# Rescheduling the router's softmax and top-2 steps and the GpSimd expert accumulation in a hand-synchronised audio-tower kernel

A Trainium2 kernel in raw Bass, reviewed for correctness before it was run.

## The reference

~~~python
import numpy as np
import jax
import jax.numpy as jnp
def _softmax(x, axis=-1):
    return jax.nn.softmax(x, axis=axis)
def _gelu(x):
    return jax.nn.gelu(x, approximate=True)
def _silu(x):
    return jax.nn.silu(x)
def _sigmoid(x):
    return jax.nn.sigmoid(x)
def _layernorm(x, axis=-1, eps=1e-05):
    m = jnp.mean(x, axis=axis, keepdims=True)
    v = jnp.var(x, axis=axis, keepdims=True)
    return (x - m) / jnp.sqrt(v + eps)
def _scatter_add(tgt, idx, src, axis=0):
    return tgt.at[idx].add(src)
def _segment_sum(src, seg, n):
    return jax.ops.segment_sum(src, seg, n)
kernel_name = 'mk_audio_tower_d1_tok_audfeat512_r4_164f15'
def setup_inputs(seed: int=0):
    np.random.seed(seed)
    _w = jnp.asarray
    def _rec_inputs():
        import jax
        import jax.numpy as jnp
        _rk = jax.random.key(seed)
        x = 7.22013e-05 + 1.00017 * jax.random.normal(jax.random.fold_in(_rk, 1), (64, 512, 128), jnp.float32)
        return x
    x = _rec_inputs()
    def _L0_tok_setup():
        import jax, jax.numpy as jnp
        import numpy as np
        PATCH_SIZES = [8, 16, 32]
        STRIDE_RATIO = 0.5
        CTX = 512
        NUM_FEATURES = 128
        D_MODEL = 128
        BATCH = 32
        def _n_patches(p):
            s = max(1, int(p * STRIDE_RATIO))
            return (CTX - p) // s + 1
        def _extract_patches(x, patch_size, stride):
            n = (x.shape[1] - patch_size) // stride + 1
            idx = jnp.arange(n)[:, None] * stride + jnp.arange(patch_size)[None, :]
            w = x[:, idx, :]
            return w.reshape(x.shape[0], n, patch_size * x.shape[2])
        def _forward(x, W0, b0, pos0, W1, b1, pos1, W2, b2, pos2, scale_emb):
            params = [(W0, b0, pos0), (W1, b1, pos1), (W2, b2, pos2)]
            outs = []
            for i, (p, (W, b, pos)) in enumerate(zip(PATCH_SIZES, params)):
                s = max(1, int(p * STRIDE_RATIO))
                pt = _extract_patches(x, p, s)
                y = jnp.einsum('bnk,dk->bnd', pt, W) + b
                n = pt.shape[1]
                y = y + pos[:, :n, :] + scale_emb[i]
                outs.append(y)
            return jnp.concatenate(outs, axis=1)
        key = jax.random.key(seed)
        ks = jax.random.split(key, 12)
        inp = {'x': jax.random.normal(ks[0], (BATCH, CTX, NUM_FEATURES), dtype=jnp.float32)}
        for i, p in enumerate(PATCH_SIZES):
            k_in = p * NUM_FEATURES
            n = _n_patches(p)
            inp[f'W{i}'] = jax.random.normal(ks[1 + 3 * i], (D_MODEL, k_in), dtype=jnp.float32) / np.sqrt(k_in)
            inp[f'b{i}'] = jax.random.normal(ks[2 + 3 * i], (D_MODEL,), dtype=jnp.float32) / np.sqrt(k_in)
            inp[f'pos{i}'] = 0.02 * jax.random.normal(ks[3 + 3 * i], (1, n, D_MODEL), dtype=jnp.float32)
        inp['scale_emb'] = jax.random.normal(ks[10], (len(PATCH_SIZES), D_MODEL), dtype=jnp.float32)
        return inp
    _L0_tok_all = _L0_tok_setup()
    _L0_tok_in = {k: v for k, v in _L0_tok_all.items() if k in ('W0', 'b0', 'pos0', 'W1', 'b1', 'pos1', 'W2', 'b2', 'pos2', 'scale_emb')}
    del _L0_tok_all
    def _L0_attn_setup():
        import jax, jax.numpy as jnp
        import numpy as np
        HEADS = 8
        DIM_HEAD = 64
        SCALE = DIM_HEAD ** (-0.5)
        DIM = 128
        INNER = HEADS * DIM_HEAD
        def sparsemax(z):
            n = z.shape[-1]
            z_sorted = jnp.flip(jnp.sort(z, axis=-1), axis=-1)
            cssv = jnp.cumsum(z_sorted, axis=-1)
            r = jnp.arange(1, n + 1, dtype=z.dtype)
            support = 1.0 + r * z_sorted > cssv
            k = jnp.sum(support, axis=-1, keepdims=True)
            tau = (jnp.take_along_axis(cssv, k - 1, axis=-1) - 1.0) / k.astype(z.dtype)
            return jnp.maximum(z - tau, 0.0)
        key = jax.random.key(seed)
        k1, k2, k3, k4 = jax.random.split(key, 4)
        B, N = (2, 512)
        x = jax.random.normal(k1, (B, N, DIM), dtype=jnp.float32)
        W_qkv = jax.random.normal(k2, (DIM, 3 * INNER), dtype=jnp.float32) * DIM ** (-0.5)
        W_out = jax.random.normal(k3, (INNER, DIM), dtype=jnp.float32) * INNER ** (-0.5)
        b_out = jax.random.normal(k4, (DIM,), dtype=jnp.float32) * 0.02
        return {'x': x, 'W_qkv': W_qkv, 'W_out': W_out, 'b_out': b_out}
    _L0_attn_all = _L0_attn_setup()
    _L0_attn_in = {k: v for k, v in _L0_attn_all.items() if k in ('W_qkv', 'W_out', 'b_out')}
    del _L0_attn_all
    def _L0_ffn_setup():
        import jax, jax.numpy as jnp
        import numpy as np
        B, S, D, F, E, NS, K = (2, 512, 128, 512, 8, 2, 2)
        key = jax.random.key(seed)
        ks = jax.random.split(key, 6)
        scale = 0.02
        def p(k, shape):
            return jax.random.normal(k, shape, jnp.float32) * scale
        return {'x': jax.random.normal(ks[0], (B, S, D), jnp.float32), 'gate_w': p(ks[1], (E, D)), 'gate_b': jnp.zeros((E,), jnp.float32), 'sw1': p(ks[2], (NS, F, D)), 'sb1': jnp.zeros((NS, F), jnp.float32), 'sw2': p(ks[3], (NS, D, F)), 'sb2': jnp.zeros((NS, D), jnp.float32), 'rw1': p(ks[4], (E, F, D)), 'rb1': jnp.zeros((E, F), jnp.float32), 'rw2': p(ks[5], (E, D, F)), 'rb2': jnp.zeros((E, D), jnp.float32)}
    _L0_ffn_all = _L0_ffn_setup()
    _L0_ffn_in = {k: v for k, v in _L0_ffn_all.items() if k in ('gate_w', 'gate_b', 'sw1', 'sb1', 'sw2', 'sb2', 'rw1', 'rb1', 'rw2', 'rb2')}
    del _L0_ffn_all
    return {'x': x, 'L0_tok_W0': _L0_tok_in['W0'], 'L0_tok_b0': _L0_tok_in['b0'], 'L0_tok_pos0': _L0_tok_in['pos0'], 'L0_tok_W1': _L0_tok_in['W1'], 'L0_tok_b1': _L0_tok_in['b1'], 'L0_tok_pos1': _L0_tok_in['pos1'], 'L0_tok_W2': _L0_tok_in['W2'], 'L0_tok_b2': _L0_tok_in['b2'], 'L0_tok_pos2': _L0_tok_in['pos2'], 'L0_tok_scale_emb': _L0_tok_in['scale_emb'], 'L0_attn_W_qkv': _L0_attn_in['W_qkv'], 'L0_attn_W_out': _L0_attn_in['W_out'], 'L0_attn_b_out': _L0_attn_in['b_out'], 'L0_ffn_gate_w': _L0_ffn_in['gate_w'], 'L0_ffn_gate_b': _L0_ffn_in['gate_b'], 'L0_ffn_sw1': _L0_ffn_in['sw1'], 'L0_ffn_sb1': _L0_ffn_in['sb1'], 'L0_ffn_sw2': _L0_ffn_in['sw2'], 'L0_ffn_sb2': _L0_ffn_in['sb2'], 'L0_ffn_rw1': _L0_ffn_in['rw1'], 'L0_ffn_rb1': _L0_ffn_in['rb1'], 'L0_ffn_rw2': _L0_ffn_in['rw2'], 'L0_ffn_rb2': _L0_ffn_in['rb2']}
def reference(x, L0_tok_W0, L0_tok_b0, L0_tok_pos0, L0_tok_W1, L0_tok_b1, L0_tok_pos1, L0_tok_W2, L0_tok_b2, L0_tok_pos2, L0_tok_scale_emb, L0_attn_W_qkv, L0_attn_W_out, L0_attn_b_out, L0_ffn_gate_w, L0_ffn_gate_b, L0_ffn_sw1, L0_ffn_sb1, L0_ffn_sw2, L0_ffn_sb2, L0_ffn_rw1, L0_ffn_rb1, L0_ffn_rw2, L0_ffn_rb2):
    import jax
    import jax.numpy as jnp
    def _L0_tok_ref(x, W0, b0, pos0, W1, b1, pos1, W2, b2, pos2, scale_emb):
        import jax, jax.numpy as jnp
        import numpy as np
        PATCH_SIZES = [8, 16, 32]
        STRIDE_RATIO = 0.5
        CTX = 512
        NUM_FEATURES = 128
        D_MODEL = 128
        BATCH = 32
        def _n_patches(p):
            s = max(1, int(p * STRIDE_RATIO))
            return (CTX - p) // s + 1
        def _extract_patches(x, patch_size, stride):
            n = (x.shape[1] - patch_size) // stride + 1
            idx = jnp.arange(n)[:, None] * stride + jnp.arange(patch_size)[None, :]
            w = x[:, idx, :]
            return w.reshape(x.shape[0], n, patch_size * x.shape[2])
        def _forward(x, W0, b0, pos0, W1, b1, pos1, W2, b2, pos2, scale_emb):
            params = [(W0, b0, pos0), (W1, b1, pos1), (W2, b2, pos2)]
            outs = []
            for i, (p, (W, b, pos)) in enumerate(zip(PATCH_SIZES, params)):
                s = max(1, int(p * STRIDE_RATIO))
                pt = _extract_patches(x, p, s)
                y = jnp.einsum('bnk,dk->bnd', pt, W) + b
                n = pt.shape[1]
                y = y + pos[:, :n, :] + scale_emb[i]
                outs.append(y)
            return jnp.concatenate(outs, axis=1)
        return _forward(x, W0, b0, pos0, W1, b1, pos1, W2, b2, pos2, scale_emb)
    def _L0_attn_ref(x, W_qkv, W_out, b_out):
        import jax, jax.numpy as jnp
        import numpy as np
        HEADS = 8
        DIM_HEAD = 64
        SCALE = DIM_HEAD ** (-0.5)
        DIM = 128
        INNER = HEADS * DIM_HEAD
        def sparsemax(z):
            n = z.shape[-1]
            z_sorted = jnp.flip(jnp.sort(z, axis=-1), axis=-1)
            cssv = jnp.cumsum(z_sorted, axis=-1)
            r = jnp.arange(1, n + 1, dtype=z.dtype)
            support = 1.0 + r * z_sorted > cssv
            k = jnp.sum(support, axis=-1, keepdims=True)
            tau = (jnp.take_along_axis(cssv, k - 1, axis=-1) - 1.0) / k.astype(z.dtype)
            return jnp.maximum(z - tau, 0.0)
        B, N, _ = x.shape
        qkv = x @ W_qkv
        q, k, v = jnp.split(qkv, 3, axis=-1)
        def to_heads(t):
            return t.reshape(B, N, HEADS, DIM_HEAD).transpose(0, 2, 1, 3)
        q, k, v = (to_heads(q), to_heads(k), to_heads(v))
        sim = jnp.einsum('bhid,bhjd->bhij', q, k) * SCALE
        attn = sparsemax(sim)
        out = jnp.einsum('bhij,bhjd->bhid', attn, v)
        out = out.transpose(0, 2, 1, 3).reshape(B, N, INNER)
        return out @ W_out + b_out
    def _L0_ffn_ref(x, gate_w, gate_b, sw1, sb1, sw2, sb2, rw1, rb1, rw2, rb2):
        import jax, jax.numpy as jnp
        import numpy as np
        B, S, D, F, E, NS, K = (2, 512, 128, 512, 8, 2, 2)
        b, s, d = x.shape
        t = x.reshape(-1, d)
        T = t.shape[0]
        hs = jax.nn.gelu(jnp.einsum('td,nfd->ntf', t, sw1) + sb1[:, None, :], approximate=False)
        shared = jnp.einsum('ntf,ndf->td', hs, sw2) + sb2.sum(axis=0)
        logits = t @ gate_w.T + gate_b
        probs = jax.nn.softmax(logits, axis=-1)
        top_v, top_i = jax.lax.top_k(probs, K)
        cw = jnp.zeros_like(probs).at[jnp.arange(T)[:, None], top_i].add(top_v)
        hr = jax.nn.gelu(jnp.einsum('td,efd->etf', t, rw1) + rb1[:, None, :], approximate=False)
        oe = jnp.einsum('etf,edf->etd', hr, rw2) + rb2[:, None, :]
        routed = jnp.einsum('etd,te->td', oe, cw)
        return (shared + routed).reshape(b, s, d)
    h = _L0_tok_ref(x, L0_tok_W0, L0_tok_b0, L0_tok_pos0, L0_tok_W1, L0_tok_b1, L0_tok_pos1, L0_tok_W2, L0_tok_b2, L0_tok_pos2, L0_tok_scale_emb)
    h = h + _L0_attn_ref(_layernorm(h, axis=-1), L0_attn_W_qkv, L0_attn_W_out, L0_attn_b_out)
    h = h + _L0_ffn_ref(_layernorm(h, axis=-1), L0_ffn_gate_w, L0_ffn_gate_b, L0_ffn_sw1, L0_ffn_sb1, L0_ffn_sw2, L0_ffn_sb2, L0_ffn_rw1, L0_ffn_rb1, L0_ffn_rw2, L0_ffn_rb2)
    return h
_drawn_inputs = setup_inputs
def setup_inputs(seed=0):
    import zlib
    import numpy as np
    out = dict(_drawn_inputs(seed))
    spreads = {'L0_ffn_gate_b': (0.0, 0.695),
     'L0_ffn_sb1': (0.0, 0.385),
     'L0_ffn_sb2': (0.0, 0.1),
     'L0_ffn_rb1': (0.0, 0.8),
     'L0_ffn_rb2': (0.0, 0.501)}
    factors = {'L0_tok_pos0': 3.926,
     'L0_tok_b1': 3.579,
     'L0_tok_pos1': 4.493,
     'L0_tok_b2': 7.552,
     'L0_tok_pos2': 6.045,
     'L0_attn_b_out': 4.539,
     'L0_ffn_gate_w': 3.972,
     'L0_ffn_rw1': 7.121,
     'L0_ffn_rw2': 6.394}
    for name, (base, spread) in spreads.items():
        noise = np.random.default_rng([zlib.crc32(name.encode()), seed]).standard_normal(out[name].shape)
        drawn = base * np.exp(spread * noise) if base else spread * noise
        out[name] = jnp.asarray(drawn.astype(out[name].dtype))
    for name, factor in factors.items():
        out[name] = (out[name] * factor).astype(out[name].dtype)
    return out
~~~

## The kernel before

This version passed the check below.

Parts that the change does not touch are left out, as marked.

~~~python
from contextlib import ExitStack
import concourse.bass as bass
from concourse import mybir
F32 = mybir.dt.float32
F32R = mybir.dt.float32r
I32 = mybir.dt.int32
ACT = mybir.ActivationFunctionType
ALU = mybir.AluOpType
AX = mybir.AxisListType
P = 128
PATCH = (8, 16, 32)
CTX = 512
NTOK = tuple((CTX - p) // (p // 2) + 1 for p in PATCH)
TOFF = (0, NTOK[0], NTOK[0] + NTOK[1])
T = sum(NTOK)
TP = T + 1
NB = 2
NT = NB * TP
IC = TP // 2
NI = (IC, T - IC)
BATCH = 64
G = BATCH // NB
HEADS, DH = 8, 64
HALF = HEADS // 2 * P
NEXP, NSH = 8, 2
FF = 512
FB = FF // P
BLOCKS = (NSH + NEXP) * FB
EPS = 1e-5
NEG = -3.0e38
XR, XM = 4, CTX // 4 + 4
XB = XR * XM
SB = 8
STEPS = BATCH // SB
CW = 2 * XB
WCH = 1024
LAG = 3
SLOTS = BLOCKS + LAG
UNITS = NB * HEADS
NEWTON = 24
def head_of(u):
    return u // 4, (u // 2) % 2, u % 2
def unit_at(s, first):
    return (s - first) // 2 if (s - first) % 2 == 0 and 0 <= (s - first) // 2 < UNITS else None
def scores_at(s):
    return unit_at(s, -1) if s > 3 else {0: 1, 2: 2}.get(s)
SCORES0_AT, ATTENTION0_AT = 38, 40
def attention_at(s):
    return unit_at(s, 1)
def transposes_at(s):
    return unit_at(s, 2)
def values_at(s):
    return unit_at(s, 4) if s > 5 else 0 if s == 5 else None
ACT_ROUNDS = (1, 3)
OUT_AT = 35
SHARED = {1: [("logits", 0, "f")], 7: [("cwT", 0, "f")],
          5: [("q", 2, "h")], 6: [("k", 2, "h")], 14: [("q", 3, "h")], 16: [("k", 3, "h")],
          10: [("mean", 0, "n")], 12: [("var", 0, "n")], 18: [("spread", 0, "n")],
          20: [("v", (0, 0, 0), "n")], 22: [("q", 0, "n")], 24: [("v", (0, 1, 0), "n")],
          25: [("k", 0, "n")], 26: [("v", (1, 0, 0), "n")], 28: [("v", (1, 1, 0), "n")],
          30: [("q", 1, "n")], 32: [("k", 1, "n")],
          34: [("v", (0, 0, 1), "n")], 36: [("mean2", 0, "h")], 37: [("v", (0, 1, 1), "n")],
          40: [("v", (1, 0, 1), "n")], 42: [("v", (1, 1, 1), "n")]}
for _e in range(NEXP):
    SHARED.setdefault(9 + 4 * _e if _e else 11, []).append(("cwB", _e, "f"))
EXP_AT, SOFTMAX_AT, TOP2_AT = 4, 5, 6
SQUARE1_AT, SQUARE2_AT = 11, 37
LN2 = {38: "var", 40: "spread"}
N_SHARED = {k: sum(x[2] == k for v in SHARED.values() for x in v) for k in "fhn"}
class Body:
    def __init__(self, f, h, n, nf, nh, nn, g, i=None):
        self.f, self.h, self.n = f, h, n
        self.nf, self.nh, self.nn = nf, nh, nn
        self.g, self.i = g, i
    def at(self, count, f=0, h=0, n=0):
        static = self.nf * f + self.nh * h + self.nn * n + count
        if self.i is None:
            return static
        return self.i * (f * self.f + h * self.h + n * self.n) + static
    def shared(self):
        k = 0
        for s in sorted(SHARED):
            for what, arg, part in SHARED[s]:
                if getattr_part(self, part):
                    yield s, k, what, arg, part
                    k += 1
def getattr_part(body, part):
    return {"f": body.f, "h": body.h, "n": body.n}[part]
def wait(eng, sem, value):
    if not isinstance(value, int) or value > 0:
        eng.wait_ge(sem, value)
def attention_and_experts(nc, run, newton):
    pass
def build(nc, xT, w0T, w1T, w2T, posT, b0, b1, b2, seT, wqkT, wvT, woutT, b_out,
          gateT, gate_b, ew, eb1, sb2T, rb2, out):
    hs = nc.dram_tensor("h_scratch", (G, P, NT), F32, kind="Internal").ap()
    with ExitStack() as keep:
        def sbuf(name, shape, dt=F32, ctx=keep):
            return ctx.enter_context(nc.sbuf_tensor(name, shape, dt))
        def sem(name):
            return keep.enter_context(nc.semaphore(name))
        banks = [keep.enter_context(nc.psum_tensor(f"bank{i}", [P, 512], F32)) for i in range(8)]
        wqk_hi, wqk_lo = sbuf("wqk_hi", [P, 1024], F32R), sbuf("wqk_lo", [P, 1024], F32R)
        wvo_hi, wvo_lo = sbuf("wvo_hi", [P, 1024], F32R), sbuf("wvo_lo", [P, 1024], F32R)
        gate_hi, gate_lo = sbuf("gate_hi", [P, NEXP], F32R), sbuf("gate_lo", [P, NEXP], F32R)
        gate_raw = sbuf("gate_raw", [P, NEXP])
        rb2_raw = sbuf("rb2_raw", [NEXP, P])
        rb2_hi, rb2_lo = sbuf("rb2_hi", [NEXP, P], F32R), sbuf("rb2_lo", [NEXP, P], F32R)
        gb = sbuf("gb", [P, NEXP])
        bo = sbuf("bo", [P, 1])
        up_bias = sbuf("up_bias", [P, BLOCKS])
        sb2 = sbuf("sb2", [P, NSH])
        sb2_sum = sbuf("sb2_sum", [P, 1])
        ident = sbuf("ident", [P, P])
        id8 = sbuf("id8", [NEXP, NEXP], F32R)
        mean_w = sbuf("mean_w", [P, P])
        later = sbuf("later", [IC, NEXP * NEXP])
        e_index = sbuf("e_index", [IC, 4 * NEXP])
        rinv = sbuf("rinv", [IC, 32])
        seg = sbuf("seg", [IC, 32])
        mhalf = sbuf("mhalf", [IC, 4])
        worst = sbuf("worst", [IC, 2])
        flag = sbuf("flag", [1, 1], I32)
        with ExitStack() as first:
            def sb1(name, shape, dt=F32):
                return sbuf(name, shape, dt, first)
            wcols = (PATCH[0] * P, PATCH[1] * P, PATCH[2] * P)
            w_hi = [sb1(f"w{i}_hi", [P, n], F32R) for i, n in enumerate(wcols)]
            w_lo = [sb1(f"w{i}_lo", [P, n], F32R) for i, n in enumerate(wcols)]
            x_hi = [sb1(f"x_hi{i}", [P, SB * XB], F32R) for i in range(2)]
            x_lo = [sb1(f"x_lo{i}", [P, SB * XB], F32R) for i in range(2)]
            raw = [sb1(f"raw{i}", [P, CW]) for i in range(2)]
            stage = [sb1(f"stage{i}", [P, SB, TP]) for i in range(2)]
            table = sb1("table", [P, T])
            bvec, svec = sb1("bvec", [P, 3]), sb1("svec", [P, 3])
            wv_raw, wo_raw = sb1("wv_raw", [DH, 1024]), sb1("wo_raw", [DH, 1024])
            small = sem("small_loaded")
            memset_done = sem("memset_done")
            raw_loaded = [sem("raw_loaded0"), sem("raw_loaded1")]
            hi_done = sem("hi_done")
            lo_done = sem("lo_done")
            const_done = sem("const_done")
            fold_done = sem("fold_done")
            fold_hi = sem("fold_hi")
            fold_lo = sem("fold_lo")
            emb_done = sem("emb_done")
            emb_out = sem("emb_out")
            h_stored = [sem("h_stored0"), sem("h_stored1")]
            chunks = [("w", 0, 0)] + [("x", 0, q) for q in range(4)] + [("w", 1, 0), ("w", 1, 1)]
            chunks += [("w", 2, q) for q in range(4)] + [("qk", 0, 0)]
            FIRSTC = len(chunks)
            def chunk_no(k, q):
                return q + 1 if isinstance(k, int) and k == 0 else (k - 1) * 4 + FIRSTC + q
            def loads(sp, k, seq):
                for c, par, before, src, n in seq:
                    wait(sp, lo_done, c - 1)
                    sp.dma_start(raw[par][:, 0:n], src).then_inc(raw_loaded[par], 16)
            def x_chunks(k):
                assert FIRSTC % 2 == 0
                for q in range(4):
                    c = chunk_no(k, q)
                    yield c, q % 2, c, (k, q)
            def loaded_value(c, par):
                return (c - par) * 8 + 16
            with nc.Block() as block:
                @block.sync
                def _(sp):
                    sp.dma_start(wv_raw[:], wvT).then_inc(small, 16)
                    sp.dma_start(wo_raw[:], woutT).then_inc(small, 16)
                    for c, (kind, a, q) in enumerate(chunks):
                        wait(sp, lo_done, c - 1)
                        src = {"w": (w0T, w1T, w2T)[a][:, q * WCH:(q + 1) * WCH] if kind == "w" else None,
                               "x": xT[q], "qk": wqkT}[kind]
                        n = CW if kind == "x" else WCH
                        sp.dma_start(raw[c % 2][:, 0:n], src).then_inc(raw_loaded[c % 2], 16)
                    def step(k, par):
                        for q in range(4):
                            c = chunk_no(k + 1, q)
                            sp.wait_ge(lo_done, c - 1)
                            sp.dma_start(raw[q % 2][:, :], xT[(k + 1) * 4 + q]).then_inc(raw_loaded[q % 2], 16)
                        store(k, par)
                    def store(k, par):
                        sp.wait_ge(emb_out, k * 4 + 4)
                        sp.dma_start(hs[bass.ds(k * 4, 4)].rearrange("g p (b t) -> p g b t", b=NB),
                                     stage[par][:].rearrange("p (g b) t -> p g b t", b=NB)).then_inc(h_stored[par], 16)
                    step(0, 0)
                    with sp.Fori(0, (STEPS - 2) // 2) as i:
                        step(i * 2 + 1, 1)
                        step(i * 2 + 2, 0)
                    store(STEPS - 1, 1)
                    for par in range(2):
                        sp.wait_ge(h_stored[par], 16 * STEPS // 2)
                @block.gpsimd
                def _(pool):
                    nc.gpsimd.memset(ident[:], 0.0)
                    nc.gpsimd.memset(later[:], 0.0)
                    nc.gpsimd.memset(mean_w[:], 1.0 / P)
                    nc.gpsimd.memset(seg[:], 1.0)
                    nc.gpsimd.memset(mhalf[:], -0.5)
                    nc.gpsimd.memset(worst[:], 0.0)
                    for r in range(16):
                        nc.gpsimd.memset(rinv[:, r:r + 17:16], 1.0 / (r + 1))
                    for e in range(NEXP):
                        nc.gpsimd.memset(e_index[:, e:e + 3 * NEXP + 1:NEXP], float(e))
                    for par in range(2):
                        nc.gpsimd.memset(stage[par][:, :, T:TP], 0.0)
                    pool.drain()
                    nc.gpsimd.memset(seg[:, 0:17:16], 0.0)
                    for first_e in range(1, NEXP):
                        nc.gpsimd.memset(later[:, first_e * NEXP:first_e * NEXP + first_e], 1.0)
                    nc.gpsimd.affine_select(out=ident[:], in_=ident[:], compare_op=ALU.not_equal, fill=1.0,
                                            base=0, pattern=[[-1, P]], channel_multiplier=1)
                    pool.drain()
                    nc.gpsimd.memset(flag[:], 0).then_inc(memset_done, 1)
                @block.scalar
                def _(act):
                    for dst, src in ((gate_raw, gateT), (rb2_raw, rb2), (bo, b_out), (up_bias, eb1),
                                     (sb2, sb2T), (table, posT), (svec, seT)):
                        act.dma_start(dst[:], src).then_inc(small, 16)
                    for s, b in enumerate((b0, b1, b2)):
                        act.dma_start(bvec[:, s:s + 1], b).then_inc(small, 16)
                    act.dma_start(gb[:], gate_b.partition_broadcast(P)).then_inc(small, 16)
                    for half in range(2):
                        act.wait_ge(fold_done, half + 1)
                        nc.scalar.activation(wvo_hi[:, half * HALF:(half + 1) * HALF], banks[half][:],
                                             ACT.Copy).then_inc(fold_hi, 1)
                    for c, (kind, a, q) in enumerate(chunks):
                        act.wait_ge(raw_loaded[c % 2], loaded_value(c, c % 2))
                        dst = (x_hi[0][:, q * CW:(q + 1) * CW] if kind == "x" else wqk_hi[:] if kind == "qk"
                               else w_hi[a][:, q * WCH:(q + 1) * WCH])
                        n = CW if kind == "x" else WCH
                        nc.scalar.activation(dst, raw[c % 2][:, 0:n], ACT.Copy).then_inc(hi_done, 1)
                    def step(k, par):
                        if not isinstance(k, int) or k >= 2:
                            act.wait_ge(emb_done, k * 4 - 4)
                        for q in range(4):
# ... lines 237 to 343 left out
        with ExitStack() as second:
            def sb2_(name, shape, dt=F32):
                return sbuf(name, shape, dt, second)
            NE = (NSH + NEXP)
# ... lines 348 to 426 left out
            HAS_HI = ("q", "k", "v", "cwT")
# ... lines 428 to 430 left out
            N_HI = hi_uses(None)
# ... lines 432 to 657 left out
            def act_body(act, body, newton):
                for s in range(SLOTS):
                    if loads_weights(body) and s % 4 == 3 and s // 4 < NE:
                        act_weights(act, s // 4)
                    if body.f and s < BLOCKS:
                        wait(act, g_lo_done, body.at(s - 1, f=BLOCKS))
                        act.wait_ge(up_done, body.at(s + 1, f=BLOCKS))
                        nc.scalar.activation(g_raw[s % 2], up[:, 0:NT], ACT.Gelu,
                                             bias=up_bias[:, s:s + 1]).then_inc(gelu_done, 1)
                    if body.f and s == EXP_AT:
                        act.wait_ge(lg_done, body.at(1, f=1))
                        nc.scalar.activation(ex[:], lg[:], ACT.Exp).then_inc(ex_done, 1)
# ... lines 670 to 725 left out
                    nc.vector.tensor_tensor(lg[:], lg[:], lmax[:].unsqueeze(2).broadcast_to([IC, 4, NEXP]),
                                            ALU.subtract).then_inc(lg_done, 1)
                elif what == "mean":
                    dve.wait_ge(sh_done, done)
                    nc.vector.tensor_tensor(xc[:], h_next[:], sh[:, 0:NT], ALU.subtract).then_inc(ln1_xc, 1)
                    nc.vector.drain().then_inc(sh_free[sh_bank(body, k)], 1)
                elif what == "mean2":
                    dve.wait_ge(sh_done, done)
                    nc.vector.tensor_tensor(xc[:], h2[:], sh[:, 0:NT], ALU.subtract).then_inc(ln2_xc, 1)
                    nc.vector.drain().then_inc(sh_free[sh_bank(body, k)], 1)
                elif what == "var":
                    dve.wait_ge(sh_done, done)
                    nc.vector.tensor_scalar(ve[:], sh[0:IC, 0:4], EPS, None, ALU.add).then_inc(ln1_ve, 1)
                    nc.vector.drain().then_inc(sh_free[sh_bank(body, k)], 1)
                elif what == "spread":
                    dve.wait_ge(sh_done, done)
                    nc.vector.tensor_tensor(xc[:], xc[:], sh[:, 0:NT], ALU.mult)
                    dve.drain()
                    nc.vector.tensor_copy(x1_hi[:], xc[:])
                    dve.drain()
                    nc.vector.tensor_tensor(x1_lo[:], xc[:], x1_hi[:].bitcast(F32), ALU.subtract).then_inc(sh_free[sh_bank(body, k)], 1)
            def softmax(dve, body):
                dve.wait_ge(ex_done, body.at(1, f=1))
                nc.vector.tensor_reduce(lsum[:], ex[:], AX.X, ALU.add)
                dve.drain()
                nc.vector.reciprocal(lrec[:], lsum[:])
                dve.drain()
                nc.vector.tensor_tensor(pr[:], ex[:], lrec[:].unsqueeze(2).broadcast_to([IC, 4, NEXP]),
                                        ALU.mult)
                dve.drain()
                nc.vector.tensor_tensor(bigger[:].rearrange("p c (i e) -> p c i e", i=NEXP),
                                        pr[:].unsqueeze(3).broadcast_to([IC, 4, NEXP, NEXP]),
                                        pr[:].unsqueeze(2).broadcast_to([IC, 4, NEXP, NEXP]),
                                        ALU.is_gt).then_inc(bigger_done, 1)
            def top2(dve, body):
                dve.wait_ge(pairs_done, body.at(1, f=1))
                nc.vector.tensor_reduce(s_col[:], pairs[:].rearrange("p c (i e) -> p c e i", i=NEXP), AX.X, ALU.add)
                nc.vector.tensor_reduce(s_row[:], pairs[:].rearrange("p c (i e) -> p c i e", i=NEXP), AX.X, ALU.add)
                dve.drain()
                nc.vector.tensor_tensor(rank[:], s_col[:], s_row[:], ALU.subtract)
                dve.drain()
                nc.vector.tensor_tensor(rank[:], rank[:], e_index[:].rearrange("p (c e) -> p c e", c=4), ALU.add)
                dve.drain()
                nc.vector.scalar_tensor_tensor(out=cw[:], in0=rank[:], scalar=1.5, in1=pr[:],
                                               op0=ALU.is_lt, op1=ALU.mult).then_inc(cw_done, 1)
            def threshold(dve, u, newton, count):
                zu, cd = z[u % 2], cand[u % 2]
                def own(n):
                    dve.wait_ge(z_read, count(3 * u + n, 3 * UNITS))
                wait(dve, over_done, count(u - 1, UNITS))
                dve.wait_ge(z_done, count(u + 1, UNITS))
                dve.nop(nofuse=True)
                for c in range(2):
                    nc.vector.max(cd[0:NI[c], c, 0:8], zu[0:NI[c], c * TP:c * TP + T])
                dve.drain()
                for c in range(2):
                    nc.vector.match_replace(z_rest[c][0:NI[c], :], cd[0:NI[c], c, 0:8],
                                            zu[0:NI[c], c * TP:c * TP + T], NEG)
                dve.drain()
                for c in range(2):
                    last = nc.vector.max(cd[0:NI[c], c, 8:16], z_rest[c][0:NI[c], :])
                last.then_inc(z_read, 1)
                own(1)
                nc.vector.tensor_tensor_scan(sums[:], seg[:], cd[:].rearrange("p c r -> p (c r)"), 0.0,
                                             ALU.mult, ALU.add).then_inc(z_read, 1)
                own(2)
                nc.vector.scalar_tensor_tensor(out=taus[:], in0=sums[:], scalar=-1.0, in1=rinv[:],
                                               op0=ALU.add, op1=ALU.mult).then_inc(z_read, 1)
                own(3)
                i = nc.vector.tensor_reduce(ntau[u % 2][:], taus[:].rearrange("p (c r) -> p c r", c=2), AX.X, ALU.max,
                                            negate=True)
                if newton:
                    dve.drain()
                    with dve.Fori(0, NEWTON) as _:
                        for c in range(2):
                            n = NI[c]
                            zc, nt = zu[0:n, c * TP:c * TP + T], ntau[u % 2][0:n, c:c + 1]
                            nc.vector.tensor_scalar(z_rest[c][0:n, :], zc, nt, 0.0, ALU.add, ALU.max)
                            dve.drain()
                            nc.vector.tensor_reduce(nsum[0:n, c:c + 1], z_rest[c][0:n, :], AX.X, ALU.add)
                            dve.drain()
                            nc.vector.tensor_scalar(z_rest[c][0:n, :], z_rest[c][0:n, :], 0.0, None, ALU.is_gt)
                            dve.drain()
                            nc.vector.tensor_reduce(ncnt[0:n, c:c + 1], z_rest[c][0:n, :], AX.X, ALU.add)
                            dve.drain()
                            nc.vector.reciprocal(nrec[0:n, c:c + 1], ncnt[0:n, c:c + 1])
                            dve.drain()
                            nc.vector.scalar_tensor_tensor(out=nsum[0:n, c:c + 1], in0=nsum[0:n, c:c + 1], scalar=-1.0,
                                                           in1=nrec[0:n, c:c + 1], op0=ALU.add, op1=ALU.mult)
                            dve.drain()
                            nc.vector.tensor_tensor(nt, nt, nsum[0:n, c:c + 1], ALU.subtract)
                            dve.drain()
                    i = nc.vector.tensor_copy(nrec[0:1, 0:1], nrec[0:1, 0:1])
                i.then_inc(ntau_done, 1)
            def dve_body(dve, body, newton):
                for s in range(SLOTS + 1):
                    if body.f and s < BLOCKS and not act_rounds(s):
                        dve.wait_ge(gelu_done, body.at(s + 1, f=BLOCKS))
                        nc.vector.tensor_copy(g_hi[s % 4][:], g_raw[s % 2]).then_inc(g_hi_dve, 1)
                    if body.f and s >= 10 and (s - 10) % 4 == 0 and (s - 10) // 4 <= NEXP:
                        c = (s - 10) // 4
                        if c == 0:
                            wait(dve, out_stored, body.at(0, f=1) * 16)
                            dve.wait_ge(dn_done, body.at(1, f=9))
                            nc.vector.scalar_tensor_tensor(out=acc[:], in0=dn[:, 0:NT], scalar=sb2_sum[:], in1=h2[:],
                                                           op0=ALU.add, op1=ALU.add).then_inc(comb_done, 1)
                        else:
                            e = c - 1
                            wait_read(dve, body, use_of(body, "cwB", e))
                            wait(dve, acc_done, body.at(e - 1, f=8))
                            dve.wait_ge(dn_done, body.at(c + 1, f=9))
                            nc.vector.tensor_tensor(tmp[e % 2], dn[:, 0:NT], cwB[e % 2], ALU.mult).then_inc(comb_done, 1)
                    u = transposes_at(s)
                    if body.h and u is not None:
                        dve.wait_ge(at_hi_done, body.at(u + 1, h=UNITS))
                        nc.vector.tensor_tensor(at_lo[u % 2][:, :, 0:T], at[0:IC, 0:NT].rearrange("p (c t) -> p c t", c=2)[:, :, 0:T],
                                                at_hi[u % 2][:, :, 0:T].bitcast(F32), ALU.subtract).then_inc(at_lo_done, 1)
                    if body.h and scores_at(s) is not None:
                        threshold(dve, scores_at(s), newton, this_group(body))
                    if body.h and s == OUT_AT:
                        dve.wait_ge(res_loaded, body.at(1, h=1) * 16)
                        dve.wait_ge(y_done, body.at(1, h=1))
                        nc.vector.scalar_tensor_tensor(out=h2[:], in0=y[:, 0:NT], scalar=bo[:], in1=h_res[:],
                                                       op0=ALU.add, op1=ALU.add).then_inc(h2_done, 1)
                    if body.h and s in LN2:
                        dve.wait_ge(ln2_pe, body.at({"var": 1, "spread": 2}[LN2[s]], h=2))
                        if LN2[s] == "var":
                            nc.vector.tensor_scalar(ve[:], z[1][0:IC, 0:4], EPS, None, ALU.add).then_inc(ln2_ve, 1)
                        else:
                            nc.vector.tensor_tensor(xc[:], xc[:], z[1][:, 0:NT], ALU.mult)
                            dve.drain()
                            nc.vector.tensor_copy(x2_hi[:], xc[:])
                            dve.drain()
                            nc.vector.tensor_tensor(x2_lo[:], xc[:], x2_hi[:].bitcast(F32), ALU.subtract).then_inc(x2_done, 1)
                    if body.f and s == SOFTMAX_AT:
                        softmax(dve, body)
                    if body.f and s == TOP2_AT:
                        top2(dve, body)
                    if body.n and s == SCORES0_AT:
                        threshold(dve, 0, newton, next_group(body))
                    for k, khi, what, arg in uses(body, s):
                        dve_shared(dve, body, k, khi, what, arg)
            def pool_body(pool, body, newton):
                for s in range(SLOTS + 1):
                    if loads_weights(body) and s % 4 == 3 and s // 4 < NE:
                        pool_weights(pool, s // 4)
                    for _, _, what, _ in uses(body, s):
                        if what == "var":
                            pool.wait_ge(ln1_ve, body.at(1, n=1))
                            nc.gpsimd.tensor_tensor(rs[:], ve[:], mhalf[:], ALU.pow).then_inc(ln1_rs, 1)
                    if body.h and LN2.get(s) == "var":
                        pool.wait_ge(ln2_ve, body.at(1, h=1))
                        nc.gpsimd.tensor_tensor(rs[:], ve[:], mhalf[:], ALU.pow).then_inc(ln2_rs, 1)
                    if body.f and s < BLOCKS:
                        pool.wait_ge(*g_hi_ready(body, s))
                        nc.gpsimd.tensor_tensor(g_lo[s % 4][:], g_raw[s % 2], g_hi[s % 4][:].bitcast(F32),
                                                ALU.subtract).then_inc(g_lo_done, 1)
                    if body.f and s == SOFTMAX_AT:
                        pool.wait_ge(bigger_done, body.at(1, f=1))
                        nc.gpsimd.tensor_tensor(pairs[:], bigger[:], later[:].unsqueeze(1).broadcast_to([IC, 4, NEXP * NEXP]),
                                                ALU.mult).then_inc(pairs_done, 1)
                    u = attention_at(s)
                    if body.h and u is not None:
                        pool.wait_ge(ntau_done, body.at(u + 1, h=UNITS))
                        nc.gpsimd.tensor_tensor(over[:], cand[u % 2][:, :, 15], ntau[u % 2][:], ALU.add).then_inc(over_done, 1)
                        pool.drain()
                        nc.gpsimd.tensor_scalar(over[:], over[:], 0.0, None, ALU.is_gt)
                        pool.drain()
                        nc.gpsimd.tensor_tensor(worst[:], worst[:], over[:], ALU.add)
                        pool.drain()
                    if body.f and s >= 14 and (s - 14) % 4 == 0 and (s - 14) // 4 < NEXP:
                        e = (s - 14) // 4
                        pool.wait_ge(comb_done, body.at(e + 2, f=9))
                        nc.gpsimd.tensor_tensor(acc[:], acc[:], tmp[e % 2], ALU.add).then_inc(acc_done, 1)
            with nc.Block() as block:
                @block.sync
                def _(sp):
                    bodies(sp, lambda b, nw: sp_body(sp, b, nw), 0, False)
                    sp.wait_ge(out_stored, 16 * G)
                    sp.wait_ge(flag_done, 1)
                    rows = sp.value_load(flag[0:1, 0:1])
                    either(sp, rows, lambda: (bodies(sp, lambda b, nw: sp_body(sp, b, nw), 1, True),
                                              sp.wait_ge(out_stored, 32 * G)))
                @block.scalar
                def _(act):
                    act.wait_ge(ready, 1)
                    bodies(act, lambda b, nw: act_body(act, b, nw), 0, False)
                    act.wait_ge(flag_done, 1)
                    rows = act.value_load(flag[0:1, 0:1])
                    either(act, rows, lambda: bodies(act, lambda b, nw: act_body(act, b, nw), 1, True))
                @block.gpsimd
                def _(pool):
                    pool.wait_ge(ready, 1)
                    bodies(pool, lambda b, nw: pool_body(pool, b, nw), 0, False)
                    pool.drain().then_inc(worst_done, 1)
                    pool.wait_ge(flag_done, 1)
                    rows = pool.value_load(flag[0:1, 0:1])
                    either(pool, rows, lambda: bodies(pool, lambda b, nw: pool_body(pool, b, nw), 1, True))
                @block.vector
                def _(dve):
                    nc.vector.memset(at[:], 0.0)
                    for r in range(2):
                        nc.vector.memset(at_hi[r][:, :, T:TP].bitcast(F32), 0.0)
                        nc.vector.memset(at_lo[r][:, :, T:TP].bitcast(F32), 0.0)
                        nc.vector.memset(cand[r][:], 0.0)
                    dve.drain()
                    nc.vector.memset(nrec[:], 1.0).then_inc(ready, 1)
                    bodies(dve, lambda b, nw: dve_body(dve, b, nw), 0, False)
                    dve.wait_ge(worst_done, 1)
                    nc.vector.tensor_scalar(nsum[:], worst[:], 0.0, float(P), ALU.is_gt, ALU.mult)
                    nc.vector.drain().then_inc(flag_sum, 1)
                    dve.wait_ge(flag_sum, 2)
                    nc.vector.tensor_copy(flag[:], shb[0][0:1, 0:1]).then_inc(flag_done, 1)
                    dve.wait_ge(flag_done, 1)
                    rows = dve.value_load(flag[0:1, 0:1])
                    either(dve, rows, lambda: bodies(dve, lambda b, nw: dve_body(dve, b, nw), 1, True))
                @block.tensor
                def _(pe):
                    pe.wait_ge(ready, 1)
                    bodies(pe, lambda b, nw: pe_body(pe, b, nw), 0, False)
                    pe.wait_ge(flag_sum, 1)
                    for c in range(2):
                        last = nc.tensor.matmul(shb[0][0:1, 0:1], nsum[0:NI[c], c:c + 1], mean_w[0:NI[c], 0:1],
                                                start=c == 0, stop=c == 1)
                    last.then_inc(flag_sum, 1)
                    pe.wait_ge(flag_done, 1)
                    rows = pe.value_load(flag[0:1, 0:1])
                    either(pe, rows, lambda: bodies(pe, lambda b, nw: pe_body(pe, b, nw), 1, True))
def kernel(x, L0_tok_W0, L0_tok_b0, L0_tok_pos0, L0_tok_W1, L0_tok_b1, L0_tok_pos1, L0_tok_W2, L0_tok_b2,
           L0_tok_pos2, L0_tok_scale_emb, L0_attn_W_qkv, L0_attn_W_out, L0_attn_b_out, L0_ffn_gate_w,
           L0_ffn_gate_b, L0_ffn_sw1, L0_ffn_sb1, L0_ffn_sw2, L0_ffn_sb2, L0_ffn_rw1, L0_ffn_rb1,
           L0_ffn_rw2, L0_ffn_rb2):
    import numpy as np
    import concourse.bacc as bacc
    from concourse.bass_utils import run_bass_kernel_spmd
    def arr(v):
        return np.asarray(v)
    xt = arr(x).reshape(G, NB, CTX // 4, 4, P).transpose(0, 4, 1, 3, 2)
    xT = np.zeros((G, P, NB, XR, XM), xt.dtype)
    xT[..., :CTX // 4] = xt
    def patch_weights(w, p):
        return arr(w).reshape(P, p, P).transpose(2, 1, 0).reshape(P, p * P)
    def column(v):
        return arr(v).reshape(-1, 1)
    wqkv = arr(L0_attn_W_qkv)
    inner = HEADS * DH
    w1 = np.concatenate([arr(L0_ffn_sw1), arr(L0_ffn_rw1)])
    w2 = np.concatenate([arr(L0_ffn_sw2), arr(L0_ffn_rw2)])
    up_w = w1.transpose(0, 2, 1)
    dn_w = w2.reshape(-1, P, FB, P).transpose(0, 3, 2, 1).reshape(-1, P, FF)
    ins = {
        "xT": xT.reshape(G, P, NB * XB),
        "w0T": patch_weights(L0_tok_W0, PATCH[0]),
        "w1T": patch_weights(L0_tok_W1, PATCH[1]),
        "w2T": patch_weights(L0_tok_W2, PATCH[2]),
        "posT": np.concatenate([arr(v)[0] for v in (L0_tok_pos0, L0_tok_pos1, L0_tok_pos2)]).T,
        "b0": column(L0_tok_b0), "b1": column(L0_tok_b1), "b2": column(L0_tok_b2),
        "seT": arr(L0_tok_scale_emb).T,
        "wqkT": wqkv[:, :2 * inner],
        "wvT": wqkv[:, 2 * inner:].reshape(P, HEADS, DH).transpose(2, 1, 0).reshape(DH, HEADS * P),
        "woutT": arr(L0_attn_W_out).reshape(HEADS, DH, P).transpose(1, 0, 2).reshape(DH, HEADS * P),
        "b_out": column(L0_attn_b_out),
        "gateT": arr(L0_ffn_gate_w).T,
        "gate_b": arr(L0_ffn_gate_b),
        "ew": np.concatenate([up_w, dn_w], axis=2),
        "eb1": np.concatenate([arr(L0_ffn_sb1), arr(L0_ffn_rb1)]).reshape(BLOCKS, P).T,
        "sb2T": arr(L0_ffn_sb2).T,
        "rb2": arr(L0_ffn_rb2),
    }
    nc = bacc.Bacc("TRN2", target_bir_lowering=False, num_devices=1)
    arrays, args = {}, []
    for name, v in ins.items():
        v = np.ascontiguousarray(v)
        arrays[f"in_{name}"] = v
        args.append(nc.dram_tensor(f"in_{name}", v.shape, mybir.dt.from_np(v.dtype), kind="ExternalInput").ap())
    out = nc.dram_tensor("out_T", (G, P, NT), F32, kind="ExternalOutput").ap()
    build(nc, *args, out)
    r = run_bass_kernel_spmd(nc, [arrays], core_ids=[0])
    got = r.results[0]["out_T"].reshape(G, P, NB, TP)[..., :T]
    return np.ascontiguousarray(got.transpose(0, 2, 3, 1).reshape(BATCH, T, P))
~~~

## The change

The FFN phase runs as 43 slots, with LayerNorm, attention and experts of neighbouring groups interleaved and ordered by explicit semaphores. The change moves the router softmax from slot 5 to slot 4 and the top-2 selection from slot 6 to slot 5, so that the combine weights are ready well before their transpose in slot 7. It also moves GpSimd's `acc += tmp` one slot later, from 14+4e to 15+4e. GpSimd then serves the next `g_lo` split before it waits for VectorE's weighted expert output.

~~~diff
--- before.py
+++ after.py
@@ -62,9 +62,9 @@
           34: [("v", (0, 0, 1), "n")], 36: [("mean2", 0, "h")], 37: [("v", (0, 1, 1), "n")],
           40: [("v", (1, 0, 1), "n")], 42: [("v", (1, 1, 1), "n")]}
 for _e in range(NEXP):
     SHARED.setdefault(9 + 4 * _e if _e else 11, []).append(("cwB", _e, "f"))
-EXP_AT, SOFTMAX_AT, TOP2_AT = 4, 5, 6
+EXP_AT, SOFTMAX_AT, TOP2_AT = 4, 4, 5
 SQUARE1_AT, SQUARE2_AT = 11, 37
 LN2 = {38: "var", 40: "spread"}
 N_SHARED = {k: sum(x[2] == k for v in SHARED.values() for x in v) for k in "fhn"}
 class Body:
@@ -892,10 +892,10 @@
                         nc.gpsimd.tensor_scalar(over[:], over[:], 0.0, None, ALU.is_gt)
                         pool.drain()
                         nc.gpsimd.tensor_tensor(worst[:], worst[:], over[:], ALU.add)
                         pool.drain()
-                    if body.f and s >= 14 and (s - 14) % 4 == 0 and (s - 14) // 4 < NEXP:
-                        e = (s - 14) // 4
+                    if body.f and s >= 15 and (s - 15) % 4 == 0 and (s - 15) // 4 < NEXP:
+                        e = (s - 15) // 4
                         pool.wait_ge(comb_done, body.at(e + 2, f=9))
                         nc.gpsimd.tensor_tensor(acc[:], acc[:], tmp[e % 2], ALU.add).then_inc(acc_done, 1)
             with nc.Block() as block:
                 @block.sync
~~~

## The check

The check is the build for the chip, then a run in the instruction-level simulator with its race detector on. The run must end, and the outputs must be finite and agree with the reference within bounds. The ways it can end:

A. it passes
B. a data race: two accesses to the same memory (SBUF, PSUM or DRAM) that nothing orders, a PSUM bank conflict among them
C. a semaphore race: a wait that different increments can meet, or an increment or clear that is not ordered with a wait and can change what the wait sees
D. deadlock or hang: instructions wait on each other for ever, whether the build finds the cycle, the simulator stops, or the run times out
E. NaN or inf turns up in an output or on the way
F. wrong values: finite, but they differ from the reference by more than the check allows
G. a read of memory that was never written or still holds another tile's data, or an access out of bounds
H. the build refuses the kernel: no space, an operand or instruction that the hardware rules do not allow, or a check of the builder such as low-precision accumulation
I. the chip stops the program with an error

## The review, before the run

**Router move, deadlock.** In slot 4 ACT runs gelu(4), which needs `g_lo_done` of 3, then the exp, which needs `lg_done` from the logits use in slot 1. VectorE in slot 4 runs the `g_hi` copy, `at_lo` for unit 1 and then `softmax`; `scores_at(4)` is None. GpSimd runs `g_lo(4)` and then waits on `bigger_done`. VectorE in slot 5 runs threshold(3), which needs `over_done` of 2 from GpSimd slot 3, and then `top2`, which waits on `pairs_done` from GpSimd slot 4. Every visible wait points backwards, so there is no cycle. `cw_done` still precedes `cwT` in slot 7.

**Router move, buffers.** `pr` is drained before `top2` reads it. `bigger` is rewritten only after `pairs_done` of the earlier group. `pairs` is rewritten only after the next `bigger_done`. `ex` is rewritten only after the next `lg_done`. These are safe.

**Accumulation counts.** The last expert is e=7, in slot 15+28=43. `range(SLOTS + 1)` covers 0 to 43, so all eight increments per group remain. `comb_done` of e+2 comes from VectorE slot 14+4e, one slot earlier. VectorE reuses `tmp[e % 2]` in slot 14+4e after `wait(dve, acc_done, body.at(e - 1, f=8))`. That needs acc(e-2), now in slot 7+4e, so there is neither deadlock nor a WAR on `tmp`. `acc` is reinitialised only after `out_stored`.

**GpSimd against itself on `acc`.** This is the place that deserves the least trust. Each `tensor_tensor(acc[:], acc[:], tmp[e % 2], ALU.add)` reads what the previous one wrote, and the adds have no drain of their own and no wait on `acc_done` on GpSimd. The kernel otherwise drains such chains: the three ops on `over` and `worst` each have a `pool.drain()`. The adds rely on indirect order, so each edge needs checking.

- While attention runs (odd slots to 31), its drains separate most of the adds. In a body without attention the `g_lo` chain must do it.
- acc(5) in slot 35 to acc(6) in slot 39: `g_lo(39)` comes first and waits for `g_hi`. That follows gelu(39), which waited for `g_lo_done` of 38, so `g_lo(37)` is complete. `g_lo(37)` follows acc(5) in GpSimd's queue. This edge is ordered.
- acc(6) to acc(7), old: acc(6) sat in slot 38, before `g_lo(39)`. acc(7) waits for `comb_done` of 9, which needs `dn_done` of 9. PE's last down matmul reads `g_lo(39)`, so `g_lo(39)`, and acc(6) ahead of it, had completed. This edge was ordered.
- acc(6) to acc(7), new: acc(6) sits in slot 39 after `g_lo(39)`, because `g_lo` comes first in the slot body. In slots 40 to 42 GpSimd issues nothing: attention ended at slot 31, `g_lo` at 39, and the LN2 pow is in slot 38. acc(7) waits only for `comb_done` of 9. VectorE's wait before that op is `acc_done` of 6, which covers acc(5). The `g_lo_done` of 40 behind `dn_done` now precedes acc(6).

No semaphore path or drain therefore runs from acc(6)'s write to acc(7)'s read and write of the same `acc`, in every group. The Trainium skill's GPSIMD Engine Reference says that completion of a Pool instruction gates whatever waits on its semaphore and does not hold back the next Pool instruction. Both adds touch the same partitions and are far apart in time, so the values would probably be right. A detector that wants same-engine order made explicit should still report the pair. The doubt is whether it exempts in-place GpSimd work. The drains on `over`, `worst` and `ident` suggest that it does not.

**Other.** Shapes, dtypes, PSUM banks and numerics are unchanged. No new uninitialised read appears.

A 30%, B 61%, C 2%, D 4%, E 0.5%, F 1.5%, G 0.5%, H 0.3%, I 0.2%.
Forecast: B.

## The result

The version failed with a data race.

~~~text
RaceCondition: Single-core race (core 0)
READ(acc) without proper synchronization with prior op WRITE(acc) which is Pool instruction #207, but this READ is only synchronized with Pool instructions through #206.
Prior Instruction I-4758 :  PL TensorTensor wait:S[comb_done]>=8 out=[dt.float32@acc_set:[[444, 128], [1, 444]]] in=[dt.float32@acc_set:[[444, 128], [1, 444]], dt.float32@rings_set+1776:[[2664, 128], [1, 444]]] op=AluOpType.add  update:S[acc_done]++1
Current Instruction I-4760 :  PL TensorTensor wait:S[comb_done]>=9 out=[dt.float32@acc_set:[[444, 128], [1, 444]]] in=[dt.float32@acc_set:[[444, 128], [1, 444]], dt.float32@rings_set+2220:[[2664, 128], [1, 444]]] op=AluOpType.add  update:S[acc_done]++1
~~~

## The repair

A later version passed the same check. Against the failing version:

~~~diff
--- before.py
+++ after.py
@@ -889,18 +889,20 @@
                         pool.wait_ge(ntau_done, body.at(u + 1, h=UNITS))
                         nc.gpsimd.tensor_tensor(over[:], cand[u % 2][:, :, 15], ntau[u % 2][:], ALU.add).then_inc(over_done, 1)
                         pool.drain()
                         nc.gpsimd.tensor_scalar(over[:], over[:], 0.0, None, ALU.is_gt)
                         pool.drain()
                         nc.gpsimd.tensor_tensor(worst[:], worst[:], over[:], ALU.add)
                         pool.drain()
                     if body.f and s >= 15 and (s - 15) % 4 == 0 and (s - 15) // 4 < NEXP:
                         e = (s - 15) // 4
+                        if e == NEXP - 1:
+                            pool.drain()
                         pool.wait_ge(comb_done, body.at(e + 2, f=9))
                         nc.gpsimd.tensor_tensor(acc[:], acc[:], tmp[e % 2], ALU.add).then_inc(acc_done, 1)
             with nc.Block() as block:
                 @block.sync
                 def _(sp):
                     bodies(sp, lambda b, nw: sp_body(sp, b, nw), 0, False)
                     sp.wait_ge(out_stored, 16 * G)
                     sp.wait_ge(flag_done, 1)
                     rows = sp.value_load(flag[0:1, 0:1])
~~~

## Why

**The fault.** GpSimd adds the eight weighted expert outputs into one buffer:

`nc.gpsimd.tensor_tensor(acc[:], acc[:], tmp[e % 2], ALU.add).then_inc(acc_done, 1)`

Each add reads what the previous add wrote. Nothing in this line orders one add after the previous add's write. The only wait is `pool.wait_ge(comb_done, body.at(e + 2, f=9))`, which follows VectorE's progress. The order must therefore come from elsewhere: from a GpSimd drain between the two adds, such as attention's, or from some other semaphore that implies a GpSimd instruction behind the earlier add has completed.

**Which pair.** The tool names an add with `wait:S[comb_done]>=8` and one with `wait:S[comb_done]>=9`. With `e + 2`, these are e=6 and e=7 of the first expert group. The `rings_set` offsets 1776 and 2220 differ by 444, one row of NT, as `tmp[0]` and `tmp[1]` would.

**Before the change.** Add e sat in slot 14+4e, so add 6 was in slot 38 and add 7 in slot 42. `g_lo(39)`, in slot 39, lay between them in GpSimd's queue. Add 7 waits for `comb_done` of 9. VectorE issues that after `dn_done` of 9, which stands for a down matmul that reads `g_lo(39)`. The completion of `g_lo(39)` carried add 6 with it.

**After the change.** Add e sits in slot 15+4e, so add 6 moves to slot 39. Within a slot the `g_lo` split is written before the add, so `g_lo(39)` now precedes add 6. The blocks end at 39 (`s < BLOCKS`, BLOCKS = 40) and attention on GpSimd ends at slot 31, so GpSimd issues nothing in slots 40 to 42. Add 7 follows in slot 43.

Behind `comb_done` of 9 stand two facts about GpSimd: `g_lo(39)` is complete, and VectorE's `wait(dve, acc_done, body.at(e - 1, f=8))` has seen 6 increments, which covers adds 0 to 5. Neither covers add 6. This fits "only synchronized with Pool instructions through #206", with the unordered write being #207. That #206 is `g_lo(39)` is inferred from the code order.

The earlier pairs stay ordered. Add e+1 in slot 19+4e comes after `g_lo(19+4e)`. Through gelu's wait on `g_lo_done`, that split implies `g_lo(17+4e)` is complete, and it lies behind add e in slot 15+4e. Only the last pair has no `g_lo` left to lean on.

**The repair.** `if e == NEXP - 1:` with `pool.drain()` makes GpSimd finish add 6 before add 7 starts. This is a cure: it supplies the missing order and does not hide the access. One drain is enough, because only the pair 6 to 7 lost its edge. It stands before the wait on `comb_done`, where GpSimd may have to wait in any case.

The line `EXP_AT, SOFTMAX_AT, TOP2_AT = 4, 4, 5` and the 15+4e schedule both stay in the passing version. The router move has nothing to do with the fault. Going back to 14+4e while keeping the router move should also restore the edge (not run).

**Not settled.** PE's waits and the store of `acc` lie in lines left out above, so the link from `dn_done` to `g_lo(39)` rests on the tool's number and on the earlier version having passed. The message shows the first group only. By the code the same pair is unordered in every group.

## On a chip

Probably little harm, but this is not settled. The Trainium skill's GPSIMD Engine Reference gives the measured stale read for partitions that a different Q7 core wrote, whereas both adds here cover the same 128 partitions, so each core reads back its own share. The page does not say whether one core's next read may overtake its own write, and no chip run is shown.

## The review in hindsight

The review was right, and it named the exact pair. The deciding step was "No semaphore path or drain therefore runs from acc(6)'s write to acc(7)'s read and write of the same `acc`, in every group." It reached this by placing `g_lo(39)` before and after the move, and by counting `acc_done` of 6 as covering the adds up to acc(5).

One small gap is real. "While attention runs (odd slots to 31), its drains separate most of the adds" leaves the pair acc(4) to acc(5) unworked. Attention in slot 31 comes before acc(4) in the slot body, so no attention drain lies between acc(4) in slot 31 and acc(5) in slot 35. In the lines shown, the pair is ordered through the `g_lo` chain: `g_lo(35)` implies `g_lo(33)`, which follows acc(4). The forecast does not depend on it.

The 30% left on a pass came from doubt over whether the detector exempts in-place work on one engine. The run shows that it does not exempt these two adds.

## What to carry to other kernels

When an instruction moves by one slot in a hand-synchronised schedule, list every pair of accesses to the same memory on the same engine, at least one of them a write, that has no drain or wait of its own, and find which other instruction's completion was carrying it. Check the position within the slot as well as the slot number, since the carrier may fall from behind the write to in front of it. Work out the last trips separately, where the stream that carried the order has already ended. The detector reported this pair on one engine even though both accesses cover the same bytes and sit in program order.
